# A change to a kernel

A Trainium2 kernel in raw Bass. Each change is traced through the code before it is run; then its result is given, and at the end why.

## The inputs

From the reference program:

~~~python
kernel_name = 'mk_adaln_d1_jaxref_r8_6333e3'
~~~

The reference program's inputs, by name, type and shape:

~~~text
L0_attn_x: float32 [16, 256, 128]
L0_attn_W_in: float32 [128, 512]
L0_attn_conv_w: float32 [256, 4]
L0_attn_conv_b: float32 [256]
L0_attn_W_x: float32 [256, 96]
L0_attn_W_dt: float32 [64, 256]
L0_attn_b_dt: float32 [256]
L0_attn_A_log: float32 [256, 16]
L0_attn_D: float32 [256]
L0_attn_W_out: float32 [256, 128]
L0_ffn_Wq: float32 [16, 64, 128]
L0_ffn_Wk: float32 [16, 64, 128]
L0_ffn_Wv: float32 [8, 64, 128]
L0_ffn_Ws: float32 [16, 8, 128]
L0_ffn_Wd: float32 [16, 8, 128]
L0_ffn_Wo: float32 [8, 128, 64]
L0_c: float32 [16, 128]
L0_wmod: float32 [128, 768]
~~~

## The kernel

This version passes the check below. Parts that the changes do not touch are left out, as marked.

~~~python
from contextlib import ExitStack
import concourse.bass as bass
import numpy as np
from concourse import mybir
F32 = mybir.dt.float32
BF16 = mybir.dt.bfloat16
ALU = mybir.AluOpType
ACT = mybir.ActivationFunctionType
AX = mybir.AxisListType
P = 128
NSEQ, L, DM = 16, 256, 128
DI, NS, NCONV, RK = 256, 16, 4, 64
H, DH, NE = 16, 64, 8
NP = NSEQ // 2
TP = 2 * L
NT = TP // P
HALF = DI // P
SLOTS = 2 * H
NCH = NS
EPS = 1e-5
def constants():
    p = np.arange(P)
    q, low = p // 32, p % 32
    ident = np.eye(P)
    mv = np.stack([(low // 16 == s) & (q == qq) & (low // 8 % 2 == b)
                   for s in range(2) for qq in range(4) for b in range(2)], 1)
    mo = np.stack([(low // 16 == b) & (q == qq) for b in range(2) for qq in range(4)], 1)
    thr = np.broadcast_to(6.0 - np.arange(NE), (P, NE))
    misc = np.broadcast_to([-0.5, 1.0], (P, 2))
    return np.concatenate([ident, mv, mo, thr, misc], 1).astype(np.float32)
class Signal:
    def __init__(self, sem, per):
        self.sem, self.per = sem, per
    def at(self, k, j):
        count = k * self.per + j
        return max(count, 0) if isinstance(count, int) else count
def grow(ap, axis, n):
    ap = ap.unsqueeze(axis)
    shape = list(ap.shape)
    shape[axis] = n
    return ap.to_broadcast(shape)
def build(nc, x, W_in, conv_w, conv_b, W_x, W_dt, b_dt, A_log, D, W_out, Wq, Wk, Wv, Ws, Wd, Wo, c_in, wmod, const, out):
    ctx = ExitStack()
    with ctx:
        def sb(name, shape, dt=F32):
            return ctx.enter_context(nc.sbuf_tensor(name, shape, dt))
        def sig(name, per=1):
            return Signal(ctx.enter_context(nc.semaphore("s_" + name)), per)
        bc_dram = nc.dram_tensor("bc_rows", [NP, 2 * NS, TP], F32).ap()
        x1_dram = nc.dram_tensor("x1_rows", [NP, P, NT, DM], F32).ap()
        gate_dram = nc.dram_tensor("gate_rows", [2, NSEQ, DM], F32).ap()
# ... lines 52 to 131 left out
        moT = sb("moT", [P, 32, NE])
        A2b = sb("A2b", [P, 32, DH])
        xr = sb("xr", [P, 2, DM])
        gb = sb("gb", [P, DM])
        ob = sb("ob", [P, 2, DM])
        wq_stage = V2[0:DH, :, :, :].rearrange("p s r d -> p (s r d)")[:, 0:H * DM].rearrange("p (h c) -> p h c", h=H)
        wk_stage = V2[0:DH, :, :, :].rearrange("p s r d -> p (s r d)")[:, H * DM:2 * H * DM].rearrange("p (h c) -> p h c", h=H)
        vst = v[:, :, :, :].rearrange("p s r d -> p (s r d)")
        wv_stage = vst[:, 0:512].rearrange("p (a c) -> p a c", a=4)
        ws_stage, wd_stage = vst[:, 512:640], vst[:, 640:768]
        wo_stage = vst[:, 768:1280].rearrange("p (e d) -> p e d", e=NE)
        wmod_stage = vst[:, 1280:2048]
        c_stage = vst[0:NSEQ, 2048:2176]
        cT, th_c, silu_c = vst[:, 2176:2192], vst[:, 2192:2208], vst[:, 2208:2224]
        g_raw, g_sign = vst[0:NSEQ, 2304:2560], vst[0:NSEQ, 2560:2816]
        g_abs = vst[0:NSEQ, 3072:3328]
        gate_rows = vst[0:NSEQ, 2816:3072].rearrange("n (g c) -> n g c", g=2)
        SETUP_DVE = 15
        def bank(name):
            return ctx.enter_context(nc.psum_tensor(name, [P, 512], F32))
        Y = [bank("Y0"), bank("Y1")]
        S = [bank("S0"), bank("S1")]
        Q, PT, O, X = bank("Q"), bank("PT"), bank("O"), bank("X")
        w_small = sig("w_small")
        su_pe, su_act, su_dve, su_gate, su_pool = sig("su_pe"), sig("su_act"), sig("su_dve"), sig("su_gate"), sig("su_pool")
        su_th = sig("su_th")
        s_xa, s_cur1, s_st1, s_mv1, s_ve1, s_rs1 = sig("xa", 16), sig("cur1"), sig("st1", 4), sig("mv1", 4), sig("ve1"), sig("rs1")
        s_xn, s_T1, s_hT, s_inp = sig("xn", 4), sig("T1"), sig("hT", 2), sig("inp", 4)
        s_xc, s_thr, s_sres, s_cv, s_thu, s_xs = sig("xc", 2), sig("thr", 2), sig("sres", 2), sig("cv", 8), sig("thu", 2), sig("xs", 2)
        s_xd, s_xds, s_bcw, s_zt, s_az, s_rz, s_ez, s_lz = (sig("xd"), sig("xds"), sig("bcw", 16), sig("zt", 2), sig("az", 2),
                                                           sig("rz", 2), sig("ez"), sig("lz"))
        s_dt, s_dtx, s_y0, s_sr2 = sig("dt"), sig("dtx"), sig("y0", 2), sig("sr2")
        s_bb = [sig("bb0", 64), sig("bb1", 64)]
        s_cb = [sig("cb0", 64), sig("cb1", 64)]
        s_dA, s_bm, s_scan, s_cm, s_ca, s_nr = (sig("dA", NCH), sig("bm", NCH), sig("scan", NCH), sig("cm", NCH), sig("ca", NCH),
                                                sig("nr", NCH))
        s_xb, s_ga, s_y1, s_y2, s_po, s_t1, s_x1, s_x1w = (sig("xb", 16), sig("ga", 16), sig("y1", 2), sig("y2"), sig("po"),
                                                           sig("t1"), sig("x1"), sig("x1w", 16))
        s_cur2, s_st2, s_mv2, s_ve2, s_rs2, s_xn2, s_T2, s_hTn = (sig("cur2"), sig("st2", 4), sig("mv2", 4), sig("ve2"),
                                                                  sig("rs2"), sig("xn2", 4), sig("T2"), sig("hTn", 2))
        s_gt, s_ga_sb, s_thv, s_score, s_chosen, s_sg, s_mix = (sig("gt", 2), sig("gall", 2), sig("thv"), sig("score", 22),
                                                                sig("chosen"), sig("sg"), sig("mix"))
        s_pp, s_ps, s_p2, s_mixT, s_bd, s_vm, s_v2 = (sig("pp", 4), sig("ps", 4), sig("p2"), sig("mixT"), sig("bd", 4),
                                                      sig("vm", 8), sig("v2", 8))
        s_v, s_hT2, s_cht, s_chc = sig("v", 2), sig("hT2"), sig("cht"), sig("chc")
        s_q, s_qs, s_sc, s_mx, s_ex, s_tp, s_pt, s_pv, s_oa = (sig("q", SLOTS // 2), sig("qs", SLOTS // 2), sig("sc", SLOTS), sig("mx", SLOTS),
                                                               sig("ex", SLOTS), sig("tp", SLOTS), sig("pt", SLOTS),
                                                               sig("pv", SLOTS), sig("oa", 8))
        s_xr, s_gb, s_rl, s_mo, s_moT, s_A2, s_bdo, s_z, s_zs, s_res, s_o1, s_ob, s_out = (
            sig("xr", 32), sig("gb", 32), sig("rl", 2), sig("mo", 2), sig("moT", 2), sig("A2", 2), sig("bdo", 2), sig("z", 8),
            sig("zs", 8), sig("res", 2), sig("o1", 2), sig("ob", 2), sig("out", 32))
        x_pairs = x.rearrange("(k s) (b t) c -> k t (s b) c", s=2, b=2)
        out_seqs = out.rearrange("n (b t) c -> n t b c", b=2)
        ENGINES = ("sync", "tensor", "scalar", "vector", "gpsimd")
        PLAN = {e: [] for e in ENGINES}
        def plan(time, *steps, **at):
            for step in steps:
                for e in ENGINES:
                    PLAN[e].append((at.get(e, time), step))
        plan(0.5, ("M2", "gate"), ("M1", "start"))
        plan(1.0, ("M2", "project"))
        plan(1.5, ("M2", "residual"), ("A2b", "attn", 1))
        plan(3.0, ("M2", "transpose"))
        for j in range(4):
            plan(2.5 + j, ("A2b", "z", 1, j))
        plan(4.0, ("A0", "gates", 0))
        plan(5.0, ("A0", "gates", 1))
        plan(5.5, ("A0", "top2"))
        plan(6.5, ("A2b", "out", 1))
        for j in range(4):
            plan(6.0 + j, ("A0", "values", j))
        plan(9.5, ("A0", "turn"), ("A0", "spread", 0))
        for rc in range(4):
            plan(11.5 + 2 * rc, ("A0", "mix", rc, 0))
            plan(12.5 + 2 * rc, ("A0", "mix", rc, 1))
            if rc < 3:
                plan(12.5 + 2 * rc, ("A0", "spread", rc + 1))
        plan(16.0, ("M0", "norm"))
        plan(18.5, ("A2a", "attn", 0))
        plan(17.0, ("M0", "transpose"))
        for j in range(4):
            plan(20.5 + j, ("A2a", "z", 0, j))
            plan(20.0 + j, ("M0", "project", j))
        plan(24.5, ("A2a", "out", 0))
        plan(24.0, ("M0", "conv", 0))
        plan(25.0, ("M0", "conv", 1))
        plan(27.0, ("M0", "xdbl"))
        plan(28.5, ("M0", "dt", 0))
        plan(29.5, ("M0", "dt", 1))
        plan(30.5, ("M0", "log"))
        for c in range(NCH):
            t = 1.5 + (14 * c) // 8
            plan(t, ("M1", "chunk", c), vector=t + 1)
            plan(t + 2, ("M1", "times_c", c))
            plan(t + 3.5 if c < NCH - 1 else 31.5, ("M1", "sum", c))
        for e in ENGINES:
            PLAN[e].sort(key=lambda entry: entry[0])
        def steps(engine, time):
            return [step for t, step in PLAN[engine] if t == time]
        LAG = {"M0": 1, "M1": 0, "M2": -1, "A0": -1, "A1": -2, "A2a": -2, "A2b": -3}
        FIRST, LAST = -1, NP + 2
        LOOP_FROM, LOOP_TO = 3, NP - 1
        def is_pair(k):
            return not isinstance(k, int) or 0 <= k < NP
        def has(stage, b):
            return is_pair(b + LAG[stage])
        def run(eng, body):
            for b in range(FIRST, LOOP_FROM):
                body(b)
            with eng.Fori(LOOP_FROM, LOOP_TO) as b:
                body(b)
            for b in range(LOOP_TO, LAST + 1):
                body(b)
        block = ctx.enter_context(nc.Block())
        @block.sync
        def _(sp):
            loads = [(cst[:, :], const), (w_in[:, :], W_in), (w_x[:, :, :], W_x.rearrange("(a p) n -> p a n", p=P)),
                     (w_dt[:, :], W_dt), (w_out[:, :, :], W_out.rearrange("(a p) n -> p a n", p=P)),
                     (cw[:, :, :], conv_w.rearrange("(a p) n -> p a n", p=P)),
                     (cb[:, :], conv_b.rearrange("(a p) -> p a", p=P)), (bdt[:, :], b_dt.rearrange("(a p) -> p a", p=P)),
                     (a_neg[:, :, :], A_log.rearrange("(a p) n -> p a n", p=P)),
                     (d_skip[:, :], D.rearrange("(a p) -> p a", p=P)),
                     (c_stage, c_in), (wmod_stage, wmod),
                     (wq_stage, Wq.rearrange("h d c -> d h c")), (wk_stage, Wk.rearrange("h d c -> d h c")),
                     (wv_stage, Wv.rearrange("(a e) d c -> (e d) a c", e=2)),
                     (ws_stage, Ws.rearrange("h e c -> (h e) c")), (wd_stage, Wd.rearrange("h e c -> (h e) c")),
                     (wo_stage, Wo.rearrange("e f d -> f e d"))]
            with nc.allow_non_contiguous_dma(reason="three vectors of 256 values, channels on partitions"):
                for dst, src in loads:
                    sp.dma_start(dst, src).then_inc(w_small.sem, 16)
            sp.wait_ge(su_gate.sem, su_gate.at(0, 1))
            sp.dma_start(gate_dram.rearrange("g n c -> n g c"), gate_rows).then_inc(su_pool.sem, 16)
            def step(k, stage, name, *a):
                if (stage, name) == ("M0", "norm"):
                    sp.wait_ge(s_xn.sem, s_xn.at(k, 0))
                    sp.dma_start(xa[:, :, :], x_pairs[k]).then_inc(s_xa.sem, 16)
                elif (stage, name) == ("M0", "xdbl"):
                    sp.wait_ge(s_xds.sem, s_xds.at(k, 1))
                    sp.dma_start(bc_dram[k], xdbl[RK:RK + 2 * NS, :]).then_inc(s_bcw.sem, 16)
                elif (stage, name) == ("M1", "chunk"):
                    if a[0] % 2 == 0:
                        g = a[0] // 2
                        rows = bc_dram[k, 2 * g:2 * g + 2, :]
                        if g == 0:
                            sp.wait_ge(s_dtx.sem, s_dtx.at(k, 1))
                        else:
                            sp.wait_ge(s_bm.sem, s_bm.at(k, 2 * (g - 1)))
                        sp.dma_start(Bb[:, g % 2], grow(rows, 0, P)).then_inc(s_bb[g % 2].sem, 16)
                        rows = bc_dram[k, NS + 2 * g:NS + 2 * g + 2, :]
                        sp.wait_ge(s_cm.sem, s_cm.at(k, 2 * (g - 1)))
                        sp.dma_start(Cb[:, g % 2], grow(rows, 0, P)).then_inc(s_cb[g % 2].sem, 16)
                elif (stage, name) == ("M2", "gate"):
                    if isinstance(k, int) and k == 0:
                        sp.wait_ge(su_pool.sem, su_pool.at(0, 16))
                    sp.wait_ge(s_x1w.sem, s_x1w.at(k, 0))
                    sp.dma_start(xb[:, :, :], x_pairs[k]).then_inc(s_xb.sem, 16)
                    sp.wait_ge(s_t1.sem, s_t1.at(k, 0))
                    sp.dma_start(ga[:, :, :], grow(gate_pairs[k], 0, P)).then_inc(s_ga.sem, 16)
                elif (stage, name) == ("M2", "residual"):
                    sp.wait_ge(s_x1.sem, s_x1.at(k, 1))
                    sp.dma_start(x1_dram[k], x1[:, :, :]).then_inc(s_x1w.sem, 16)
                elif name == "attn":
                    s = a[0]
                    if isinstance(k, int):
                        sp.wait_ge(s_x1w.sem, s_x1w.at(k, 16))
                    sp.wait_ge(s_ob.sem, s_ob.at(k, s))
                    sp.dma_start(xr[:, :, :], x1_dram[k, :, 2 * s:2 * s + 2, :]).then_inc(s_xr.sem, 16)
                    sp.wait_ge(s_o1.sem, s_o1.at(k, s))
                    sp.dma_start(gb[:, :], grow(gate_seqs[2 * k + s], 0, P)).then_inc(s_gb.sem, 16)
                elif name == "out":
                    s = a[0]
                    sp.wait_ge(s_ob.sem, s_ob.at(k, s + 1))
                    sp.dma_start(out_seqs[2 * k + s], ob[:, :, :]).then_inc(s_out.sem, 16)
            gate_pairs = gate_dram[0].rearrange("(k s) c -> k s c", s=2)
            gate_seqs = gate_dram[1]
            def body(b):
                for i in range(2 * SLOTS):
                    for stage, *a in steps("sync", i / 2):
                        if has(stage, b):
                            step(b + LAG[stage], stage, *a)
            run(sp, body)
            sp.wait_ge(s_out.sem, s_out.at(NP, 0))
        @block.tensor
        def _(pe):
# ... lines 316 to 348 left out
            def fill(b, frees, lag, j):
                if freed[0] is not None:
                    s, lag0, j0 = freed[0]
                    pe.wait_ge(s.sem, s.at(b + lag0, j0))
                freed[0] = (frees, lag, j)
            def step(b, stage, name, *a):
                lag = LAG[stage]
                k = b + lag
                if (stage, name) == ("M0", "transpose"):
                    fill(b, s_hT, lag, 2)
                    pe.wait_ge(s_xn.sem, s_xn.at(k, 4))
                    for t in range(NT):
                        last = nc.tensor.transpose(X[:, t * P:(t + 1) * P], xn[:, t, :], ident)
                    last.then_inc(s_T1.sem, 1)
                elif (stage, name) == ("M0", "project"):
                    m = a[0]
                    fill(b, (s_xc if m < 2 else s_sres), lag, m % 2 + 1)
                    pe.wait_ge(s_hT.sem, s_hT.at(k, 2))
                    nc.tensor.matmul(X[:, :], w_in[:, m * P:(m + 1) * P], hT[:, :], start=True, stop=True).then_inc(s_inp.sem, 1)
                elif (stage, name) == ("M0", "xdbl"):
                    fill(b, s_xds, lag, 1)
                    pe.wait_ge(s_xs.sem, s_xs.at(k, 2))
                    for m in range(HALF):
                        last = nc.tensor.matmul(X[0:RK + 2 * NS, :], w_x[:, m, :], xs[:, m, :], start=(m == 0), stop=(m == 1))
                    last.then_inc(s_xd.sem, 1)
                elif (stage, name) == ("M0", "dt"):
                    m = a[0]
                    fill(b, s_rz, lag, m + 1)
                    pe.wait_ge(s_xds.sem, s_xds.at(k, 1))
                    nc.tensor.matmul(X[:, :], w_dt[:, m * P:(m + 1) * P], xdbl[0:RK, :], start=True, stop=True).then_inc(s_zt.sem, 1)
                elif (stage, name) == ("M1", "sum"):
# ... lines 380 to 384 left out
                    nc.tensor.matmul(Y[m][:, :], ident, bx[:, c % 3, 0, :], start=(c < 2), stop=(c >= NCH - 2)).then_inc(s_nr.sem, 1)
                elif (stage, name) == ("M2", "project"):
                    fill(b, s_t1, lag, 1)
                    pe.wait_ge(s_y2.sem, s_y2.at(k, 1))
# ... lines 389 to 392 left out
                    last.then_inc(s_po.sem, 1)
                elif (stage, name) == ("M2", "transpose"):
                    fill(b, s_hTn, lag, 2)
                    pe.wait_ge(s_xn2.sem, s_xn2.at(k, 4))
                    for t in range(NT):
                        last = nc.tensor.transpose(X[:, t * P:(t + 1) * P], xn[:, t, :], ident)
                    last.then_inc(s_T2.sem, 1)
                elif name == "gates":
                    fill(b, s_ga_sb, lag, a[0] + 1)
                    pe.wait_ge(s_hTn.sem, s_hTn.at(k, 2))
# ... lines 403 to 406 left out
                    last.then_inc(s_gt.sem, 1)
                elif name == "values":
                    t = a[0]
                    fill(b, s_ps, lag, t + 1)
                    nc.tensor.matmul(X[:, :], hT2n[:, t * P:(t + 1) * P], wv_t[:, :], start=True, stop=True).then_inc(s_pp.sem, 1)
                elif name == "mix":
                    rc, s = a
                    fill(b, s_v2, lag, 2 * rc + s + 1)
                    pe.wait_ge(s_p2.sem, s_p2.at(k, 1))
                    pe.wait_ge(s_bd.sem, s_bd.at(k, rc + 1))
                    for r in range(8):
                        last = nc.tensor.matmul(X[:, r * DH:(r + 1) * DH],
                                                bd[:, r, 8 * s:8 * s + 8, :].rearrange("p a h -> p (a h)"),
                                                P2[:, 8 * rc + r, :], start=True, stop=True)
                    last.then_inc(s_vm.sem, 1)
                elif name == "z":
# ... lines 423 to 426 left out
                    for r in range(8):
                        last = nc.tensor.matmul(X[0:DH, r * DH:(r + 1) * DH], A2b[:, 8 * j + r, :],
                                                bdo[:, 8 * j + r, :, :].rearrange("p k e -> p (k e)"), start=True, stop=True)
                    last.then_inc(s_z.sem, 1)
                elif name == "out":
                    s = a[0]
                    fill(b, s_o1, lag, s + 1)
                    pe.wait_ge(s_zs.sem, s_zs.at(k, 4 * s + 4))
                    for bb in range(2):
                        for e in range(NE):
                            last = nc.tensor.matmul(X[:, bb * P:(bb + 1) * P],
                                                    zT[:, 8 * e + 4 * bb:8 * e + 4 * bb + 4, :].rearrange("p g r -> p (g r)"),
                                                    wo_t[:, e, :], start=(e == 0), stop=(e == NE - 1))
                    last.then_inc(s_res.sem, 1)
            def project_q(k, n):
                s, h = divmod(2 * n, H)
                if n == 0:
                    pe.wait_ge(s_hT2.sem, s_hT2.at(k, 1))
                pe.wait_ge(s_qs.sem, s_qs.at(k, n))
                for j in range(2):
                    last = nc.tensor.matmul(Q[:, j * L:(j + 1) * L], m_qk[:, h + j, :], hT2[:, s * L:(s + 1) * L],
                                            start=True, stop=True)
                last.then_inc(s_q.sem, 1)
            def scores(k, i):
                s = i // H
                pe.wait_ge(s_qs.sem, s_qs.at(k, i // 2 + 1))
                pe.wait_ge(s_ex.sem, s_ex.at(k, i - 1))
                for it in range(2):
                    last = nc.tensor.matmul(S[i % 2][:, it * L:(it + 1) * L], qs[:, i // 2 % 2, i % 2, it * P:(it + 1) * P],
                                            hT2[:, s * L:(s + 1) * L], start=True, stop=True)
                last.then_inc(s_sc.sem, 1)
            def turn_probs(k, i):
                pe.wait_ge(s_ex.sem, s_ex.at(k, i + 1))
                pe.wait_ge(s_pt.sem, s_pt.at(k, i))
                for jt in range(2):
                    for it in range(2):
                        last = nc.tensor.transpose(PT[:, jt * L + it * P:jt * L + (it + 1) * P],
                                                   Pm[:, i % 2, it, jt * P:(jt + 1) * P], ident)
                last.then_inc(s_tp.sem, 1)
            def attend(k, i):
                s, h = divmod(i, H)
                if h == 0:
                    pe.wait_ge(s_v.sem, s_v.at(k, s + 1))
                if i % 4 == 0:
                    pe.wait_ge(s_oa.sem, s_oa.at(k, i // 4))
                pe.wait_ge(s_pt.sem, s_pt.at(k, i + 1))
                for it in range(2):
                    for jt in range(2):
                        o = ((h % 4) * 2 + it) * DH
                        last = nc.tensor.matmul(O[:, o:o + DH], PTs[:, i % 2, jt, it * P:(it + 1) * P],
                                                v[:, s, jt * H + h, :], start=(jt == 0), stop=(jt == 1))
                last.then_inc(s_pv.sem, 1)
            def body(b):
                k = b + LAG["A1"]
                heads = has("A1", b)
                if heads:
                    project_q(k, 0)
                    project_q(k, 1)
                    scores(k, 0)
                    scores(k, 1)
                for i in range(SLOTS):
                    if heads:
                        turn_probs(k, i)
                    for stage, *a in steps("tensor", i):
                        if has(stage, b):
                            step(b, stage, *a)
                    if heads:
                        if i + 2 < SLOTS:
                            scores(k, i + 2)
                        if i:
                            attend(k, i - 1)
                        if i % 2 == 0 and i + 4 < SLOTS:
                            project_q(k, i // 2 + 2)
                    for stage, *a in steps("tensor", i + 0.5):
                        if has(stage, b):
                            step(b, stage, *a)
                if heads:
                    attend(k, SLOTS - 1)
                s, lag, j = freed[0]
                freed[0] = (s, lag - 1, j)
            run(pe, body)
        @block.scalar
        def _(act):
            act.wait_ge(su_pe.sem, su_pe.at(0, 1))
            nc.scalar.activation(cT, X[:, 0:NSEQ], ACT.Copy).then_inc(su_act.sem, 1)
            act.wait_ge(w_small.sem, w_small.at(0, 16 * 18))
            nc.scalar.activation(a_neg[:, :, :], a_neg[:, :, :], ACT.Exp).then_inc(su_th.sem, 1)
            act.wait_ge(su_act.sem, su_act.at(0, 1))
            nc.scalar.activation(th_c, cT, ACT.Tanh, scale=0.5).then_inc(su_th.sem, 1)
            act.wait_ge(su_pe.sem, su_pe.at(0, 2))
            nc.scalar.activation(wv_t[:, :], X[:, :], ACT.Copy, scale=0.5).then_inc(su_act.sem, 1)
            act.wait_ge(su_pe.sem, su_pe.at(0, 3))
            nc.scalar.activation(wg_t[:, 0].rearrange("p e h -> p h e"), X[:, 0:P].rearrange("p (h e) -> p h e", e=NE), ACT.Copy)
            nc.scalar.activation(wg_t[:, 1].rearrange("p e h -> p h e"), X[:, P:2 * P].rearrange("p (h e) -> p h e", e=NE),
                                 ACT.Copy).then_inc(su_act.sem, 1)
            for i in range(2):
                act.wait_ge(su_pe.sem, su_pe.at(0, 4 + i))
                nc.scalar.activation(wo_t[:, 4 * i:4 * i + 4, :].rearrange("p e f -> p (e f)"), X[0:DH, :], ACT.Copy)\
                    .then_inc(su_act.sem, 1)
            for i in range(4):
                act.wait_ge(su_pe.sem, su_pe.at(0, 6 + i))
                nc.scalar.activation(m_qk[:, 4 * i:4 * i + 4, :].rearrange("p e f -> p (e f)"), X[:, :], ACT.Copy,
                                     scale=float(DH) ** -0.5).then_inc(su_act.sem, 1)
            act.wait_ge(su_pe.sem, su_pe.at(0, 10))
            nc.scalar.activation(mod_t[:, :, :].rearrange("p a n -> p (a n)"), X[:, 0:4 * NSEQ], ACT.Copy).then_inc(su_act.sem, 1)
            act.wait_ge(su_pe.sem, su_pe.at(0, 11))
            nc.scalar.activation(g_raw, X[0:NSEQ, 0:2 * DM], ACT.Copy).then_inc(su_act.sem, 1)
            act.wait_ge(su_dve.sem, su_dve.at(0, SETUP_DVE))
            def step(k, stage, name, *a):
                if (stage, name) == ("M0", "transpose"):
                    act.wait_ge(s_T1.sem, s_T1.at(k, 1))
                    act.wait_ge(s_cur1.sem, s_cur1.at(k, 1))
                    act.wait_ge(s_inp.sem, s_inp.at(k, 0))
                    for s in range(2):
                        nc.scalar.activation(hT[:, s * L:(s + 1) * L], X[:, s * L:(s + 1) * L], ACT.Identity,
                                             bias=cur1[:, 0, s:s + 1], scale=cur1[:, 1, s:s + 1]).then_inc(s_hT.sem, 1)
                elif (stage, name) == ("M0", "project"):
                    m = a[0]
                    act.wait_ge(s_inp.sem, s_inp.at(k, m + 1))
                    if m < 2:
                        act.wait_ge(s_cv.sem, s_cv.at(k, 4 * (m - 1)))
                        nc.scalar.activation(xcp[:, m, :, NCONV - 1:], X[:, :].rearrange("p (s t) -> p s t", s=2), ACT.Copy)\
                            .then_inc(s_xc.sem, 1)
                    else:
                        act.wait_ge(s_sres.sem, s_sres.at(k, m - 2))
                        nc.scalar.activation(thr_res[:, :], X[:, :], ACT.Tanh, scale=0.5).then_inc(s_thr.sem, 1)
                elif (stage, name) == ("M0", "conv"):
                    m = a[0]
                    act.wait_ge(s_cv.sem, s_cv.at(k, 4 * m + 4))
                    act.wait_ge(s_xs.sem, s_xs.at(k, m))
                    nc.scalar.activation(th_u[:, :], u[:, :], ACT.Tanh).then_inc(s_thu.sem, 1)
                elif (stage, name) == ("M0", "xdbl"):
                    act.wait_ge(s_xd.sem, s_xd.at(k, 1))
                    act.wait_ge(s_zt.sem, s_zt.at(k, 0))
                    act.wait_ge(s_bcw.sem, s_bcw.at(k, 0))
                    nc.scalar.activation(xdbl[:, :], X[0:RK + 2 * NS, :], ACT.Copy).then_inc(s_xds.sem, 1)
                elif (stage, name) == ("M0", "dt"):
                    m = a[0]
                    act.wait_ge(s_zt.sem, s_zt.at(k, m + 1))
# ... lines 566 to 569 left out
                    nc.scalar.activation(lz[:, m, :], X[:, :], ACT.Abs, bias=bdt[:, m:m + 1]).then_inc(s_az.sem, 1)
                elif (stage, name) == ("M0", "log"):
                    act.wait_ge(s_az.sem, s_az.at(k, 2))
                    flat = lz[:, :, :].rearrange("p a t -> p (a t)")
# ... lines 574 to 576 left out
                elif (stage, name) == ("M1", "chunk"):
# ... lines 578 to 585 left out
                    last.then_inc(s_dA.sem, 1)
                elif (stage, name) == ("M2", "transpose"):
                    act.wait_ge(s_T2.sem, s_T2.at(k, 1))
                    act.wait_ge(s_cur2.sem, s_cur2.at(k, 1))
# ... lines 590 to 592 left out
                    for s in range(2):
                        nc.scalar.activation(hT2n[:, s * L:(s + 1) * L], X[:, s * L:(s + 1) * L], ACT.Identity,
                                             bias=cur2[:, 0, s:s + 1], scale=cur2[:, 1, s:s + 1]).then_inc(s_hTn.sem, 1)
                elif name == "gates":
                    act.wait_ge(s_gt.sem, s_gt.at(k, a[0] + 1))
                    if a[0] == 0:
# ... lines 599 to 606 left out
                    last.then_inc(s_ga_sb.sem, 1)
                elif name == "top2":
                    act.wait_ge(s_ga_sb.sem, s_ga_sb.at(k, 2))
                    nc.scalar.activation(thv, gall[:, :, 0, :], ACT.Tanh, scale=0.5).then_inc(s_thv.sem, 1)
                elif name == "values":
                    t = a[0]
                    act.wait_ge(s_pp.sem, s_pp.at(k, t + 1))
# ... lines 614 to 617 left out
                    nc.scalar.activation(psb[:, t * 512:(t + 1) * 512], X[:, :], ACT.Copy).then_inc(s_ps.sem, 1)
                elif name == "mix":
                    rc, s = a
                    act.wait_ge(s_vm.sem, s_vm.at(k, 2 * rc + s + 1))
                    act.wait_ge(s_p2.sem, s_p2.at(k, 1))
                    nc.scalar.activation(V2[:, s, 8 * rc:8 * rc + 8, :], X[:, :].rearrange("p (r d) -> p r d", r=8), ACT.Copy)\
                        .then_inc(s_v2.sem, 1)
                elif name == "z":
# ... lines 626 to 633 left out
            def exps(k, i):
                s, h = divmod(i, H)
                act.wait_ge(s_mx.sem, s_mx.at(k, i + 1))
                act.wait_ge(s_tp.sem, s_tp.at(k, i - 1))
                if h == 0:
                    if is_pair(k - 1):
                        act.wait_ge(s_rl.sem, s_rl.at(k - 1, s + 1))
                for it in range(2):
                    last = nc.scalar.activation(Pm[:, i % 2, it, :], S[i % 2][:, it * L:(it + 1) * L], ACT.Exp,
                                                bias=nmax[:, i % 2, it:it + 1], accum_out=lsum[:, s, it, h:h + 1])
                last.then_inc(s_ex.sem, 1)
            def copy_probs(k, i):
                act.wait_ge(s_tp.sem, s_tp.at(k, i + 1))
                act.wait_ge(s_pv.sem, s_pv.at(k, i - 1))
                nc.scalar.activation(PTs[:, i % 2, :, :].rearrange("p j i -> p (j i)"), PT[:, :], ACT.Copy).then_inc(s_pt.sem, 1)
            def copy_attn(k, n):
                s, part = divmod(n, 4)
                act.wait_ge(s_pv.sem, s_pv.at(k, 4 * n + 4))
                if part == 0:
                    act.wait_ge(s_A2.sem, s_A2.at(k, s))
                nc.scalar.activation(attn[:, :, 4 * part:4 * part + 4, :],
                                     O[:, :].rearrange("p (h b d) -> p b h d", h=4, b=2), ACT.Copy).then_inc(s_oa.sem, 1)
            def hand_over(k):
                act.wait_ge(s_chosen.sem, s_chosen.at(k, 1))
                if is_pair(k - 1):
                    act.wait_ge(s_mo.sem, s_mo.at(k - 1, 1))
                    nc.scalar.activation(chosen_t[:, :, :], chosen_c[:, :, 2 * H:4 * H], ACT.Copy).then_inc(s_cht.sem, 1)
                    act.wait_ge(s_cht.sem, s_cht.at(k - 1, 1))
                nc.scalar.activation(chosen_c[:, :, :], chosen[:, :, 1, :], ACT.Copy).then_inc(s_chc.sem, 1)
            def body(b):
                k = b + LAG["A1"]
                heads = has("A1", b)
                if heads:
                    hand_over(k)
                    exps(k, 0)
                for i in range(SLOTS):
                    if heads and i + 1 < SLOTS:
                        exps(k, i + 1)
                    for stage, *a in steps("scalar", i):
                        if has(stage, b):
                            step(b + LAG[stage], stage, *a)
                    if heads:
                        copy_probs(k, i)
                        if i and i % 4 == 0:
                            copy_attn(k, i // 4 - 1)
                    for stage, *a in steps("scalar", i + 0.5):
                        if has(stage, b):
                            step(b + LAG[stage], stage, *a)
                if heads:
                    copy_attn(k, 7)
            run(act, body)
        @block.vector
        def _(dve):
            dve.wait_ge(w_small.sem, w_small.at(0, 16 * 18))
            n = [0]
            def setup(ins):
                ins.then_inc(su_dve.sem, 1)
                n[0] += 1
                return n[0]
# ... lines 693 to 714 left out
            def norm(k, src, ready, st, mv, ve, rs, dst, cur, part, s_st, s_mv, s_ve, s_rs, s_dst, s_cur, s_turned, s_hn):
# ... lines 716 to 731 left out
                for t in range(NT):
                    nc.vector.tensor_scalar(dst[:, t, :], src[:, t, :], mv[:, t, 0:1], rs[:, t:t + 1], ALU.subtract, ALU.mult)\
                        .then_inc(s_dst.sem, 1)
            def step(k, stage, name, *a):
                if (stage, name) == ("M0", "norm"):
                    dve.wait_ge(s_xa.sem, s_xa.at(k, 16))
                    norm(k, xa, s_xa, stat, mv1, ve1, rs1, xn, cur1, 0, s_st1, s_mv1, s_ve1, s_rs1, s_xn, s_cur1, s_T1, s_hT)
                elif (stage, name) == ("M0", "project"):
                    m = a[0] - 2
                    if m >= 0:
                        dve.wait_ge(s_thr.sem, s_thr.at(k, m + 1))
                        dve.wait_ge(s_sr2.sem, s_sr2.at(k, 0))
                        nc.vector.scalar_tensor_tensor(out=sres1[:, m, :], in0=thr_res[:, :], scalar=1.0, in1=X[:, :],
                                                       op0=ALU.add, op1=ALU.mult).then_inc(s_sres.sem, 1)
                elif (stage, name) == ("M0", "conv"):
                    m = a[0]
                    dve.wait_ge(s_xc.sem, s_xc.at(k, m + 1))
# ... lines 749 to 760 left out
                    nc.vector.scalar_tensor_tensor(out=xs[:, m, :], in0=th_u[:, :], scalar=1.0, in1=u[:, :],
                                                   op0=ALU.add, op1=ALU.mult).then_inc(s_xs.sem, 1)
                elif (stage, name) == ("M0", "dt"):
                    m = a[0]
                    dve.wait_ge(s_az.sem, s_az.at(k, m + 1))
# ... lines 766 to 779 left out
                elif (stage, name) == ("M1", "chunk"):
# ... lines 781 to 784 left out
                    nc.vector.tensor_tensor_scan(flat, dA[:, c % 2].rearrange("p j s t -> p (j s t)"), flat, 0.0,
                                                 ALU.mult, ALU.add).then_inc(s_scan.sem, 1)
                elif (stage, name) == ("M2", "gate"):
                    dve.wait_ge(s_nr.sem, s_nr.at(k, NCH))
                    dve.wait_ge(s_y0.sem, s_y0.at(k, 2))
# ... lines 790 to 793 left out
                    nc.vector.tensor_tensor(y[:, :, :], y[:, :, :], sres2[:, :, :], ALU.mult).then_inc(s_y2.sem, 1)
                elif (stage, name) == ("M2", "residual"):
                    dve.wait_ge(s_po.sem, s_po.at(k, 1))
                    dve.wait_ge(s_ga.sem, s_ga.at(k, 16))
# ... lines 798 to 805 left out
                    norm(k, x1, s_x1, stat2, mv2, ve2, rs2, xn, cur2, 2, s_st2, s_mv2, s_ve2, s_rs2, s_xn2, s_cur2, s_T2, s_hTn)
                elif name == "top2":
                    g3 = gall[:, :, :, :].rearrange("p e v n -> p e (v n)")
                    dve.wait_ge(s_ga_sb.sem, s_ga_sb.at(k, 2))
# ... lines 810 to 831 left out
                    nc.vector.tensor_tensor(mixn.rearrange("p t e h -> p e t h"),
                                            thv.rearrange("p e (t h) -> p e t h", t=NT),
                                            chosen[:, :, 0, :].rearrange("p e (t h) -> p e t h", t=NT), ALU.mult)\
                        .then_inc(s_mix.sem, 1)
                elif name == "turn":
                    dve.wait_ge(s_ps.sem, s_ps.at(k, 4))
                    dve.wait_ge(s_vm.sem, s_vm.at(k, 0))
# ... lines 839 to 843 left out
                    nc.vector.transpose(mixT[:, :, :].rearrange("p r h -> p h r"),
                                        mixn.rearrange("p t e h -> p h (t e)")).then_inc(s_mixT.sem, 1)
                elif name == "spread":
                    rc = a[0]
                    dve.wait_ge(s_mixT.sem, s_mixT.at(k, 1))
                    dve.wait_ge(s_vm.sem, s_vm.at(k, 2 * rc))
                    if rc == 0:
                        if is_pair(k - 2):
                            dve.wait_ge(s_z.sem, s_z.at(k - 2, 8))
                    for blk in range(16):
                        last = nc.vector.tensor_scalar(bd[:, :, blk, :], mixT[:, 8 * rc:8 * rc + 8, :], mask_v[:, blk:blk + 1],
                                                       None, ALU.mult)
                    last.then_inc(s_bd.sem, 1)
                elif name == "attn":
# ... lines 858 to 861 left out
                    if s == 0:
                        dve.wait_ge(s_chc.sem, s_chc.at(k, 1))
                        ch = chosen_c[:, :, 0:2 * H]
                    else:
                        moved = is_pair(k + 1)
                        if moved:
                            dve.wait_ge(s_cht.sem, s_cht.at(k, 1))
                        ch = chosen_t[:, :, :] if moved else chosen_c[:, :, 2 * H:4 * H]
                    nc.vector.tensor_tensor(mo[:, :, :], ch, grow(rl[:, :], 1, NE), ALU.mult).then_inc(s_mo.sem, 1)
                    dve.wait_ge(s_mo.sem, s_mo.at(k, s + 1))
                    nc.vector.transpose(moT[:, :, :].rearrange("p r e -> p e r"), mo[:, :, :]).then_inc(s_moT.sem, 1)
                    dve.wait_ge(s_oa.sem, s_oa.at(k, 4 * s + 4))
                    dve.wait_ge(s_z.sem, s_z.at(k, 4 * s))
                    nc.vector.transpose(A2b[:, :, :].rearrange("p r d -> p d r"),
                                        attn[:, :, :, :].rearrange("p b h d -> p d (b h)")).then_inc(s_A2.sem, 1)
                    if s == 0:
                        if is_pair(k + 1):
                            dve.wait_ge(s_vm.sem, s_vm.at(k + 1, 8))
                    dve.wait_ge(s_moT.sem, s_moT.at(k, s + 1))
                    for blk in range(8):
                        last = nc.vector.tensor_scalar(bdo[:, :, blk, :], moT[:, :, :], mask_o[:, blk:blk + 1], None, ALU.mult)
                    last.then_inc(s_bdo.sem, 1)
                elif name == "out":
                    s = a[0]
                    dve.wait_ge(s_res.sem, s_res.at(k, s + 1))
                    dve.wait_ge(s_gb.sem, s_gb.at(k, 16 * (s + 1)))
                    dve.wait_ge(s_out.sem, s_out.at(k, 16 * s))
                    nc.vector.tensor_tensor(ob[:, :, :], X[:, 0:2 * DM].rearrange("p (b c) -> p b c", b=2),
                                            grow(gb[:, :], 1, 2), ALU.mult).then_inc(s_o1.sem, 1)
                    dve.wait_ge(s_o1.sem, s_o1.at(k, s + 1))
                    dve.wait_ge(s_xr.sem, s_xr.at(k, 16 * (s + 1)))
                    nc.vector.tensor_tensor(ob[:, :, :], ob[:, :, :], xr[:, :, :], ALU.add).then_inc(s_ob.sem, 1)
            def hand_over(k):
                dve.wait_ge(s_hTn.sem, s_hTn.at(k, 2))
                dve.wait_ge(s_sc.sem, s_sc.at(k, 0))
                nc.vector.tensor_copy(hT2[:, :], hT2n[:, :]).then_inc(s_hT2.sem, 1)
            def turn_values(k, s):
                dve.wait_ge(s_v2.sem, s_v2.at(k, 8))
                dve.wait_ge(s_pv.sem, s_pv.at(k, 0))
                nc.vector.transpose(v[:, s, :, :].rearrange("p g d -> p d g"),
                                    V2[:, s, :, :].rearrange("p r d -> p d r")).then_inc(s_v.sem, 1)
            def copy_q(k, n):
                dve.wait_ge(s_q.sem, s_q.at(k, n + 1))
                dve.wait_ge(s_sc.sem, s_sc.at(k, 2 * n - 2))
                nc.vector.tensor_copy(qs[:, n % 2, :, :].rearrange("p j t -> p (j t)"), Q[:, :]).then_inc(s_qs.sem, 1)
            def row_max(k, i):
                dve.wait_ge(s_sc.sem, s_sc.at(k, i + 1))
                dve.wait_ge(s_ex.sem, s_ex.at(k, i - 1))
                nc.vector.tensor_reduce(nmax[:, i % 2, :], S[i % 2][:, :].rearrange("p (i j) -> p i j", i=2), AX.X, ALU.max,
                                        negate=True).then_inc(s_mx.sem, 1)
            def body(b):
                k = b + LAG["A1"]
                heads = has("A1", b)
                if heads:
                    hand_over(k)
                    copy_q(k, 0)
                    copy_q(k, 1)
                    row_max(k, 0)
                    row_max(k, 1)
                for i in range(SLOTS):
                    if heads:
                        if i + 2 < SLOTS:
                            row_max(k, i + 2)
                        if i % 2 == 0 and i + 4 < SLOTS:
                            copy_q(k, i // 2 + 2)
                        if i in (0, 3):
                            turn_values(k, i // 3)
                    for time in (i, i + 0.5):
                        for stage, *a in steps("vector", time):
                            if has(stage, b):
                                step(b + LAG[stage], stage, *a)
            run(dve, body)
        @block.gpsimd
        def _(pool):
            pool.wait_ge(su_dve.sem, su_dve.at(0, SETUP_DVE))
            def step(k, stage, name, *a):
                if (stage, name) in (("M0", "norm"), ("M2", "residual")):
                    ve, rs, s_ve, s_rs, s_xn_ = (ve1, rs1, s_ve1, s_rs1, s_xn) if stage == "M0" else (ve2, rs2, s_ve2, s_rs2, s_xn2)
                    pool.wait_ge(s_ve.sem, s_ve.at(k, 1))
                    pool.wait_ge(s_xn_.sem, s_xn_.at(k, 0))
                    nc.gpsimd.tensor_tensor(rs[:, :], ve[:, :], minus_half.to_broadcast([P, NT]), ALU.pow).then_inc(s_rs.sem, 1)
                elif (stage, name) == ("M1", "chunk"):
                    c = a[0]
                    g, m = divmod(c, 2)
                    if c == 0:
                        pool.wait_ge(s_dtx.sem, s_dtx.at(k, 1))
                    pool.wait_ge(s_bb[g % 2].sem, s_bb[g % 2].at(k, 16 * (g // 2 + 1)))
                    pool.wait_ge(s_nr.sem, s_nr.at(k, max(c - 2, 0)))
                    nc.gpsimd.tensor_tensor(bx[:, c % 3], grow(dtx[:, m, :], 1, 2), Bb[:, g % 2], ALU.mult).then_inc(s_bm.sem, 1)
                elif (stage, name) == ("M1", "times_c"):
                    c = a[0]
                    g = c // 2
                    pool.wait_ge(s_scan.sem, s_scan.at(k, c + 1))
                    pool.wait_ge(s_cb[g % 2].sem, s_cb[g % 2].at(k, 16 * (g // 2 + 1)))
                    nc.gpsimd.tensor_tensor(bx[:, c % 3], bx[:, c % 3], Cb[:, g % 2], ALU.mult).then_inc(s_cm.sem, 1)
                    pool.wait_ge(s_cm.sem, s_cm.at(k, c + 1))
                    nc.gpsimd.tensor_tensor(bx[:, c % 3, 0], bx[:, c % 3, 0], bx[:, c % 3, 1], ALU.add).then_inc(s_ca.sem, 1)
            def body(b):
                for i in range(2 * SLOTS):
                    for stage, *a in steps("gpsimd", i / 2):
                        if has(stage, b):
                            step(b + LAG[stage], stage, *a)
            run(pool, body)
_INS = ["L0_attn_x", "L0_attn_W_in", "L0_attn_conv_w", "L0_attn_conv_b", "L0_attn_W_x", "L0_attn_W_dt", "L0_attn_b_dt",
        "L0_attn_A_log", "L0_attn_D", "L0_attn_W_out", "L0_ffn_Wq", "L0_ffn_Wk", "L0_ffn_Wv", "L0_ffn_Ws", "L0_ffn_Wd",
        "L0_ffn_Wo", "L0_c", "L0_wmod"]
def kernel(**inputs):
    import concourse.bacc as bacc
    from concourse.bass_utils import run_bass_kernel_spmd
    nc = bacc.Bacc("TRN2", target_bir_lowering=False, num_devices=1)
    arrays, args = {}, []
    for name in _INS:
        a = np.ascontiguousarray(inputs[name])
        arrays[f"in_{name}"] = a
        args.append(nc.dram_tensor(f"in_{name}", a.shape, mybir.dt.from_np(a.dtype), kind="ExternalInput").ap())
    shape_only = constants()
    arrays["in_constants"] = shape_only
    args.append(nc.dram_tensor("in_constants", shape_only.shape, F32, kind="ExternalInput").ap())
    out = nc.dram_tensor("out_x", (NSEQ, L, DM), F32, kind="ExternalOutput").ap()
    build(nc, *args, out)
    r = run_bass_kernel_spmd(nc, [arrays], core_ids=[0])
    return r.results[0]["out_x"]
~~~

## The check

Each version is built for the chip and then run in the instruction-level simulator with its race detector on. The run must end, and the outputs must be finite and agree with the reference within bounds. A version can fail by a data race, a semaphore race, a deadlock, NaN or inf, wrong values, a read of memory that it has not written, or a refusal by the build. The simulator fills memory that was never written with NaN and refuses most reads of bytes that still belong to an earlier tile.

## Change 1, to the kernel above

~~~diff
--- before.py
+++ after.py
@@ -193,26 +193,26 @@
         plan(1.5, ("M2", "residual"), ("A2b", "attn", 1))
         plan(3.0, ("M2", "transpose"))
         for j in range(4):
-            plan(2.5 + j, ("A2b", "z", 1, j))
-        plan(4.0, ("A0", "gates", 0))
-        plan(5.0, ("A0", "gates", 1))
-        plan(5.5, ("A0", "top2"))
+            plan(2.5 + j, ("A2b", "z", 1, j), scalar=3.0 + j)
+        plan(4.0, ("A0", "gates", 0), scalar=4.5)
+        plan(5.0, ("A0", "gates", 1), scalar=5.5)
+        plan(6.0, ("A0", "top2"), scalar=6.0)
         plan(6.5, ("A2b", "out", 1))
         for j in range(4):
-            plan(6.0 + j, ("A0", "values", j))
-        plan(9.5, ("A0", "turn"), ("A0", "spread", 0))
+            plan(6.0 + j, ("A0", "values", j), scalar=6.5 + j)
+        plan(10.0, ("A0", "turn"), ("A0", "spread", 0))
         for rc in range(4):
-            plan(11.5 + 2 * rc, ("A0", "mix", rc, 0))
-            plan(12.5 + 2 * rc, ("A0", "mix", rc, 1))
+            plan(11.5 + 2 * rc, ("A0", "mix", rc, 0), scalar=12.0 + 2 * rc)
+            plan(12.5 + 2 * rc, ("A0", "mix", rc, 1), scalar=13.0 + 2 * rc)
             if rc < 3:
                 plan(12.5 + 2 * rc, ("A0", "spread", rc + 1))
         plan(16.0, ("M0", "norm"))
         plan(18.5, ("A2a", "attn", 0))
-        plan(17.0, ("M0", "transpose"))
+        plan(18.0, ("M0", "transpose"), scalar=18.5)
         for j in range(4):
-            plan(20.5 + j, ("A2a", "z", 0, j))
-            plan(20.0 + j, ("M0", "project", j))
-        plan(24.5, ("A2a", "out", 0))
+            plan(20.5 + j, ("A2a", "z", 0, j), scalar=21.0 + j)
+            plan(20.0 + j, ("M0", "project", j), vector=20.5 + j)
+        plan(25.5, ("A2a", "out", 0))
         plan(24.0, ("M0", "conv", 0))
         plan(25.0, ("M0", "conv", 1))
         plan(27.0, ("M0", "xdbl"))
@@ -487,12 +487,12 @@
                 for i in range(SLOTS):
                     if heads:
                         turn_probs(k, i)
+                        if i + 2 < SLOTS:
+                            scores(k, i + 2)
                     for stage, *a in steps("tensor", i):
                         if has(stage, b):
                             step(b, stage, *a)
                     if heads:
-                        if i + 2 < SLOTS:
-                            scores(k, i + 2)
                         if i:
                             attend(k, i - 1)
                         if i % 2 == 0 and i + 4 < SLOTS:
@@ -919,6 +919,9 @@
                     row_max(k, 0)
                     row_max(k, 1)
                 for i in range(SLOTS):
+                    for stage, *a in steps("vector", i):
+                        if has(stage, b):
+                            step(b + LAG[stage], stage, *a)
                     if heads:
                         if i + 2 < SLOTS:
                             row_max(k, i + 2)
@@ -926,10 +929,9 @@
                             copy_q(k, i // 2 + 2)
                         if i in (0, 3):
                             turn_values(k, i // 3)
-                    for time in (i, i + 0.5):
-                        for stage, *a in steps("vector", time):
-                            if has(stage, b):
-                                step(b + LAG[stage], stage, *a)
+                    for stage, *a in steps("vector", i + 0.5):
+                        if has(stage, b):
+                            step(b + LAG[stage], stage, *a)
             run(dve, body)
         @block.gpsimd
         def _(pool):
~~~

### Trace

1. The diff, hunk by hunk.
 - A2b z: scalar time moves from 2.5+j to 3.0+j (bank X, `s_zs`).
 - gates: scalar 4.5 and 5.5. top2: 5.5 becomes 6.0 on all engines.
 - values: scalar 6.5+j (X, `s_ps`).
 - turn and spread 0: 9.5 becomes 10.0.
 - mix: scalar 12.0+2rc and 13.0+2rc (X, `s_v2`).
 - M0 transpose: 17.0 becomes 18.0, scalar 18.5 (X, `s_hT`).
 - A2a z: scalar 21.0+j. M0 project: vector 20.5+j. A2a out: 24.5 becomes 25.5.
 - Tensor body: `scores(k, i + 2)` moves ahead of the integer-time steps (banks S0, S1).
 - Vector body: integer-time steps move ahead of `row_max`, `copy_q`, `turn_values`.
 - No tile, shape, semaphore or wait is added or removed.

2. How order is formed. `PLAN[e].append((at.get(e, time), step))` followed by `PLAN[e].sort(key=lambda entry: entry[0])` is a stable sort on time alone. Steps with equal time on one engine keep the order of the `plan` calls. Bank X passes from step to step through `fill`, which on PE waits for the previous X user's release. Therefore the scalar and vector order of X users must agree with PE's order.

3. `scores` hoist. For i=0, `scores(k,2)` waits `s_qs` 2 (`copy_q(k,1)`, in the vector prologue) and `s_ex` 1 (`exps(k,0)`). For i=22, `scores(k,24)` waits `s_qs` 13, from `copy_q(k,12)` on vector at i=20, fed by `project_q(k,12)` on PE at i=20. For i=29, `scores(k,31)` waits `s_qs` 16, from `copy_q(k,15)` at i=26. None of these needs a PE step of the same i. S[i%2] is reused only after `s_ex.at(k, i+1)`, and `exps(k,i)` itself follows `s_mx` of `row_max(k,i)`. The hoist closes on those waits.

4. Vector body. Integer-time vector steps are now top2 (6.0), turn and spread 0 (10.0), norm (16.0), conv (24.0, 25.0). Can one of them wait on work that needs this slot's `row_max(i+2)`? top2 at 6.0 waits `s_ga_sb` 2, from scalar gates 1 at 5.5. Scalar at i=5 has passed `exps(k,6)`, which needs `row_max(k,6)`, issued on vector at i=4. conv 0 at 24.0 waits `s_xc` and `s_thu`; scalar conv at 24.0 comes after `exps(k,25)`, whose `row_max` ran at i=23. No cycle arises there.

5. Bank X in slots 20 to 25. PE: project0 20.0, z0 20.5, project1 21.0, z1 21.5, project2 22.0, z2 22.5, project3 23.0, z3 23.5, out 25.5. Scalar: project0 20.0; at 21.0 z0 then project1, because the loop plans z j before project j and z0 was appended in the j=0 trip; at 22.0 z1, project2; at 23.0 z2, project3; at 24.0 z3. The orders agree. Vector project2 at 22.5 waits `s_thr` from scalar 22.0, and PE's z2 waits for `s_sres`; vector reaches it after `copy_q(k,13)`, fed by `project_q(k,13)`, which PE issues ahead of z2. That part holds.

6. Bank X in slots 11 to 19. PE: mix(0,0) 11.5, mix(0,1) 12.5, up to mix(3,0) 17.5, transpose 18.0, mix(3,1) 18.5. Scalar: 12.0, 13.0, up to mix(3,0) 18.0, transpose 18.5, mix(3,1) 19.0. The sequences are the same.

7. Bank X in slots 2 to 9. PE: z0 2.5, M2 transpose 3.0, z1 3.5, gates0 4.0, z2 4.5, gates1 5.0, z3 5.5, values0 6.0, out 6.5, values1 7.0. Scalar by time: 3.0 holds both M2 transpose and z0; then z1 4.0, gates0 4.5, z2 5.0, gates1 5.5, z3 6.0 and top2, values0 6.5. Which comes first at 3.0? `plan(3.0, ("M2", "transpose"))` is called before the `for j` loop that plans z. The stable sort keeps transpose ahead of z0 on scalar, the reverse of PE's order. Before the change z0 stood at 2.5, ahead of it.

8. Does a wait rescue that swap? The first body holding both is b=3: M2 has k=2, A2b has k=0. Scalar reaches `act.wait_ge(s_T2.sem, s_T2.at(k, 1))`, count 3, and can issue nothing later until PE's third M2 transpose completes. PE has issued z(1,0) into X and comes to the transpose: `fill(b, s_hTn, lag, 2)` first waits on whatever `freed[0]` holds from z. PE's z opening lines and scalar's z lines are left out. Yet the printed `pe.wait_ge(s_zs.sem, s_zs.at(k, 4 * s + 4))` in out shows `s_zs` counting four copied z tiles per sequence, and `("s_zs", 8)` gives eight per pair. z(1,0) is the fifth, so the release wanted is `s_zs` 5 while four exist.

9. Who raises `s_zs` to 5? The scalar step has a branch `elif name == "z"`; the printed vector branches have none, and the Trainium skill's PSUM page says GpSimd and DMA cannot touch PSUM. The copy out of X is thus scalar's z0, queued behind scalar's transpose. PE waits for scalar z0; scalar waits for PE's transpose. The ScalarE queue is strict FIFO by the same page, and these waits stand in program order. The cycle is closed on every schedule. If PE's unseen fill for z released something else, the transpose would overwrite X before z0 was copied, but the printed protocol makes that unlikely.

10. Before b=3: b=1 and b=2 have M2 without A2b (k=-2 and -1), so the swap has no partner and those bodies proceed. The A0 and A1 orders checked in steps 3 to 6 hold there.

11. Weighing. The other moves keep X's order across engines. The tie at 3.0 inverts z0 and the M2 transpose on scalar against PE, which is certain once b=3 is reached, with no earlier fault seen in the printed code. The forecast is a hang at b=3, with PE in the transpose's `fill` and scalar on `s_T2`.

Verdict before the run: it deadlocks (chance of passing: 4 in 100).

### Result

The version deadlocked.

~~~text
DeadlockException: Deadlock detected!
simulate(): machine quiescent with 5 timeline(s) still parked — deadlock:
  Core 0: ACT waits for PE, PE waits for ACT.
  The program has branches, so an instruction said to be still to come may never run.
  Core 0: ACT is stuck at I-5784 (EventSemaphore, just before kernel.py:594): s_T2 (Sem159) is 2 and must be >= 3. PE I-1767 (Matmult, kernel.py:398) would add 1, but comes 4 instructions after I-10828, where PE is stuck; 2 more instructions would add to it.
  Core 0: PE is stuck at I-10828 (FusedRegOps, just before kernel.py:398): s_zs (Sem196) is 4 and must be >= 5. ACT I-5801 (Activation, kernel.py:632) would add 1, but comes 7 instructions after I-5784, where ACT is stuck; 35 more instructions would add to it.
  Core 0: DVE is stuck at I-8430 (EventSemaphore, just before kernel.py:910): s_sc (Sem181) is 38 and must be >= 39. PE I-1642 (Matmult, kernel.py:455) adds 1 on each pass of its loop, and PE is stuck in that loop at I-10828; 127 more instructions would add to it.
  Core 0: SP is stuck at I-10802 (FusedRegOps, just before kernel.py:304): s_ob (Sem199) is 1 and must be >= 2. DVE I-8563 (TensorTensor, kernel.py:893) would add 1, but comes 70 instructions after I-8430, where DVE is stuck; 8 more instructions would add to it.
  Core 0: PL is stuck at I-10491 (EventSemaphore, just before kernel.py:958): s_scan (Sem141) is 50 and must be >= 51. DVE I-8413 (TensorScalarPtr, kernel.py:785) adds 1 on each pass of its loop, and DVE is stuck in that loop at I-8430; 31 more instructions would add to it.
~~~

## Trying a fix

Steps 7 to 9 found this fault: ACT holds at `s_T2` 2, needing 3, while PE's `fill` holds at `s_zs` 4, needing 5. With PE's order kept, the repair must put scalar `z` 0 before the transpose; moving only the transpose's scalar time to 3.5 keeps every retimed `z`.

~~~diff
--- before.py
+++ after.py
@@ -192,5 +192,5 @@
         plan(1.0, ("M2", "project"))
         plan(1.5, ("M2", "residual"), ("A2b", "attn", 1))
-        plan(3.0, ("M2", "transpose"))
+        plan(3.0, ("M2", "transpose"), scalar=3.5)
         for j in range(4):
             plan(2.5 + j, ("A2b", "z", 1, j), scalar=3.0 + j)
~~~

Scalar now runs z0 at 3.0, the transpose at 3.5, z1 at 4.0 and gates 0 at 4.5, which is PE's order in bank X. At 3.5 the transpose follows `copy_probs(k, 3)`, whose `s_tp` and `s_pv` counts come from earlier PE work, so no cycle is visible. No count or allocation changes. The remaining risk is a left-out wait or a race in the moved steps that the hang hid; the printed orders make a pass likely. Chance of passing: 88 in 100.

The patched version passed the check.

The run confirms that placing scalar's z0 before the M2 transpose clears the hang; the patched version was not run on a chip. The patch cures the fault and adds no wait. Its only concession is that scalar's transpose comes half a slot later. Calling `plan` for z before the transpose would also put z0 first on scalar (not run). The other moved steps passed together, and no run tested one alone.

## Why change 1 failed

`PLAN[e].sort(key=lambda entry: entry[0])` compares times only, so a tie falls to the order of the `plan` calls. The rule comes from the code: two engines deadlock when each waits for an increment that the other issues only after its own wait. Before the change scalar's z0 stood at 2.5, ahead of the transpose at 3.0. A chip would hang too, since both are real semaphore waits in each engine's own stream (not run).

The trace in hindsight. Steps 7 to 9 decided it, and the message bears out their order and counts. Step 8 quotes `("s_zs", 8)`; the code has `sig("zs", 8)`, with the same count of 8. Steps 8 and 9 rested on left-out z lines for what PE's z hands to `fill` and for scalar's copy; the message settles both, with PE stuck on `s_zs` just before the transpose and an ACT Activation owing the increment. The patched version keeps the other reorderings and passes, which supports them in the simulator.

To carry over. When a change moves one engine's slot for steps that share a PSUM bank, list the steps in sorted order on each engine, ties resolved by plan-call order, and check that the producer's and the releaser's orders still agree.
